# Relational and attention graph layers with fusion, gating and final normalization

A Trainium2 kernel in raw Bass, and a series of changes to it. Each change is traced through the code, then its result is given.

For each layer and each tile of 128 nodes, the Pool engine gathers table rows into the buffers slots["A"], slots["B"], slots["t8"] and slots["t7"], eight or up to seven rows per node at a time. For each such group the vector engine forms logits under a running maximum, the scalar engine exponentiates them into wgt and into the last column of zx, and the vector engine multiplies rows into zx and reduces them into acc, while another reduce builds the relation sum rel. At the end of a tile end_tile forms hr and hg, and the tensor engine transposes, fuses and gates them and computes the next layer's table rows. Semaphores order the engines: s_landed reports gathers, s_free hands buffers back, and s_logit, s_wgt, s_wcol, s_acc and s_h2 link the steps, each compared with a counter that every engine keeps for itself.

## The inputs

The reference program's inputs, by name, type and shape:

~~~text
x: float32 [3125, 128]
src: int32 [103125]
dst: int32 [103125]
edge_type_16: int32 [103125]
edge_weight: float32 [103125]
L0_gnn_W_rel: float32 [3, 16, 128, 128]
L0_gnn_b_rel: float32 [3, 128]
L0_gnn_W_loop: float32 [3, 128, 128]
L0_gnn_W_gat: float32 [3, 128, 128]
L0_gnn_attn_l: float32 [3, 4, 32]
L0_gnn_attn_r: float32 [3, 4, 32]
L0_gnn_b_gat: float32 [3, 128]
L0_gnn_W_fuse: float32 [256, 128]
L0_gnn_b_fuse: float32 [128]
L0_gnn_W_gate: float32 [129, 128]
L0_gnn_b_gate: float32 [128]
~~~

## The kernel

This version passes the check below. Parts that the changes do not touch are left out, as marked.

~~~python
from contextlib import ExitStack
import concourse.bass as bass
from concourse import mybir
ALU = mybir.AluOpType
ACT = mybir.ActivationFunctionType
AX = mybir.AxisListType
F32 = mybir.dt.float32
BF16 = mybir.dt.bfloat16
I32 = mybir.dt.int32
U32 = mybir.dt.uint32
P = 128
PAIR = 16
BLOCK = 64
ELL = BLOCK + PAIR
NEG = -1.0e30
LEAST = -1.0e37
SLOPE = 0.2
EPS = 1e-5
def gnn_kernel(nc, x, src, dst, etype, eweight, W_rel, b_rel, W_loop, W_gat, attn_l, attn_r, b_gat,
               W_fuse, b_fuse, W_gate, b_gate, out):
    N, D = x.shape
    E = src.shape[0]
    L, R = W_rel.shape[0], W_rel.shape[1]
    H, DH = attn_l.shape[1], attn_l.shape[2]
    assert D == P and H * DH == D
    T = -(-N // P)
    NP_ = T * P
    EP = 125
    EC = E // EP
    assert EP * EC == E
    ROW = 2 * D + H
    NULL = NP_ * R
    EX = DH + 1
    M_START, M_CNT, M_ID, M_ER = 0, 1, 2, 4
    M_LOOP = M_ER + H
    M_X = M_LOOP + D
    META = M_X + D
    ZW = D + H + H + D
    HB = 25
    assert EC % (3 * HB) == 0 and T % 2 == 1
    RC = R // 4
    assert RC * D == 512
    LOWER_BY = 16 * BLOCK // 2
    LO = 64
    HI = NP_ // LO
    CLS = P
    CONSTS = 17
    ROUNDS = EC // (3 * HB)
    ER_AHEAD = T - 2 * ROUNDS
    assert ER_AHEAD == 3 and ROUNDS % 2 == 1 and T > ROUNDS + 8
    assert HI == 2 * T and T <= HB
    with ExitStack() as ctx:
        def sb(name, shape, dt=F32):
            return ctx.enter_context(nc.sbuf_tensor(name, shape, dt))
        def ps(name, shape):
            return ctx.enter_context(nc.psum_tensor(name, shape, F32))
        def sem(name):
            return ctx.enter_context(nc.semaphore(name))
        def dram(name, shape, dt=F32):
            return nc.dram_tensor(name, shape, dt).ap()
# ... lines 61 to 114 left out
        HUB = T + 1
# ... lines 116 to 127 left out
        PAIRS = (HB + 1) // 2
        W = PAIRS * LO + HI * HB // 2
# ... lines 130 to 151 left out
        GROUPS = dict(A=8, B=8, t8=8, t7=7)
        PIECES = dict(t4=4, t2=2, t1=1)
        GA = ("A", "B", "t8", *PIECES)
        GK = dict(GROUPS, **PIECES)
        TAIL = GA[2:]
# ... lines 157 to 170 left out
        blk_start = sb("blk_start", [P, 1])
        blk_left = sb("blk_left", [P, 1])
        blk_start_u = sb("blk_start_u", [P, 1], U32)
        blk_f = sb("blk_f", [P, 2, ELL])
        er_cur = sb("er_cur", [P, 1, H])
        raw = sb("raw", [P, 9, H])
        leaky = sb("leaky", [P, 9, H])
        top = sb("top", [P, 1, H])
        peak = sb("peak", [P, 1, H])
        logit = sb("logit", [P, 9, H])
        zx = sb("zx", [P, 9, H, EX])
        acc = sb("acc", [P, H, EX])
        rel = sb("rel", [P, D])
        rden = sb("rden", [P, H, 1])
        hg = sb("hg", [P, H, DH])
        hr = sb("hr", [P, D])
        hrT = sb("hrT", [P, P])
        hgT = sb("hgT", [P, P])
        hc = sb("hc", [P, P])
        th = sb("th", [P, P])
        y = sb("y", [P, D])
        yo = [sb(f"yo{i}", [P, D]) for i in range(2)]
        stats = sb("stats", [P, 6])
        mv = sb("mv", [P, 2])
        ve = sb("ve", [P, 1])
        nv = sb("newton", [P, 2])
        nv_i = sb("newton_i", [P, 1], I32)
        ps_rel = ps("ps_rel", [P, 512])
        ps_gat = ps("ps_gat", [P, 512])
        ps_mix = ps("ps_mix", [P, 512])
        ps_z = ps("ps_z", [P, 512])
        ps_tab = [ps(f"ps_tab{i}", [P, 512]) for i in range(2)]
        ps_cnt = ps("ps_cnt", [P, 512])
        ps_xT = [ps_rel[:, 0:P]] * 2 + [ps_mix[:, 0:P]] * 2
        mix = [ps_mix[:, 128 * i:128 * i + 128] for i in range(4)]
        rel_part = ps_rel[:, 0:D]
        wgt = ps_cnt[:, 0:9 * H].rearrange("p (k h o) -> p k h o", h=H, o=1)
        s_const = sem("const_ready")
        s_wload = sem("weights_loaded")
        s_wrload = sem("first_relation_weights_loaded")
        s_bload = sem("biases_loaded")
        s_dload = sem("dst_loaded")
        s_eload = sem("edges_loaded")
        s_ewload = sem("edge_weights_loaded")
        s_xload = sem("x_loaded_to_meta")
        s_xin = [sem(f"xin{i}_loaded") for i in range(4)]
        s_xin_used = [sem(f"xin{i}_used") for i in range(4)]
        s_xT_ps = sem("xT_in_psum")
# ... lines 219 to 274 left out
        s_landed = {b: sem(f"slots_{b}_landed") for b in GA[:2]}
        s_blk_ld = sem("block_fetched")
        s_landed |= {b: sem(f"slots_{b}_landed") for b in GA[2:]}
        s_lowered = sem("landed_counts_lowered")
        s_free = {b: sem(f"slots_{b}_free") for b in GROUPS}
        s_tile = sem("tile_started")
        s_raw = sem("raw_logits_ready")
        s_top = sem("running_top_ready")
        s_leaky = sem("leaky_ready")
        s_peak = sem("peak_ready")
        s_keep = sem("top_kept")
        s_logit = sem("logits_ready")
        s_part = sem("relation_part_summed")
        s_wgt = sem("weights_ready")
        s_wcol = sem("weight_columns_ready")
        s_scaled = sem("sums_rescaled")
        s_acc = sem("sums_updated")
        s_rden = sem("denominators_inverted")
        s_h2 = sem("node_sums_ready")
        s_T_ps = sem("node_sums_transposed")
        s_T = sem("transposed_sums_ready")
        s_fuse = sem("fused_in_psum")
        s_hc = sem("fused_ready")
        s_gate_ps = sem("gate_in_psum")
        s_th = sem("gate_ready")
        s_id = sem("ids_staged")
        s_norm = sem("norm_step")
        s_gated = sem("gating_step")
        s_yo = sem("normed_ready")
        s_out = sem("output_saved")
        def bc(ap, n):
            return ap.rearrange("p (o f) -> p o f", o=1).to_broadcast([ap.shape[0], n, ap.shape[1]])
        def bc_last(ap, n):
            return ap.rearrange("p (f o) -> p f o", o=1).to_broadcast([ap.shape[0], ap.shape[1], n])
        def counter(eng, name, value):
            reg = eng.alloc_register(name)
            eng.reg_mov(reg, value)
            return reg
        def pair_loops(eng, first, pairs, in_first, n_lowered, n_land, pair):
            with eng.If(in_first > first):
                with eng.Fori(first, in_first):
                    pair(hub=False)
            with eng.If(pairs > BLOCK // PAIR):
                left = counter(eng, f"left_{nc.next_id()}", 0)
                blocks = counter(eng, f"blocks_{nc.next_id()}", 0)
                now = counter(eng, f"now_{nc.next_id()}", 0)
                low = counter(eng, f"low_{nc.next_id()}", 0)
                eng.reg_sub(left, pairs, BLOCK // PAIR)
                eng.reg_sub(blocks, pairs, 1)
                eng.reg_alu(blocks, blocks, (BLOCK // PAIR).bit_length() - 1, ALU.logical_shift_right)
                with eng.Fori(0, eng.snap(blocks, min_val=1, max_val=E // BLOCK)):
                    eng.wait_ge(s_lowered, n_lowered)
                    eng.reg_add(n_lowered, n_lowered, 1)
                    for b in ("A", "B"):
                        eng.reg_sub(low, n_land[b], LOWER_BY)
                        eng.reg_alu(n_land[b], low, 16 * GK[b], ALU.max)
                    eng.reg_alu(now, left, BLOCK // PAIR, ALU.min)
                    eng.reg_sub(left, left, now)
                    with eng.Fori(0, eng.snap(now, min_val=1, max_val=BLOCK // PAIR)):
                        pair(hub=True)
        def load_slots(eng, t):
            n = eng.value_load(tile_slots[0:1, bass.ds(t, 1)], min_val=PAIR, max_val=E)
            pairs = counter(eng, f"pairs_{nc.next_id()}", 0)
            in_first = counter(eng, f"in_first_{nc.next_id()}", 0)
            eng.reg_alu(pairs, n, PAIR.bit_length() - 1, ALU.logical_shift_right)
            eng.reg_alu(in_first, pairs, BLOCK // PAIR, ALU.min)
            return n, eng.snap(pairs, min_val=1, max_val=E // PAIR), eng.snap(in_first, min_val=1, max_val=BLOCK // PAIR)
        def tail_groups(eng, n, group):
            for b, mask in (("t8", 8), ("t7", 7)):
                has = counter(eng, f"has_{nc.next_id()}", 0)
                eng.reg_alu(has, n, mask, ALU.bitwise_and)
                with eng.If(eng.snap(has, min_val=0, max_val=mask) > 0):
                    group(b)
        def pieces(eng, n, run):
            for b, K in PIECES.items():
                has = counter(eng, f"has_{nc.next_id()}", 0)
                eng.reg_alu(has, n, K, ALU.bitwise_and)
                with eng.If(eng.snap(has, min_val=0, max_val=K) > 0):
                    run(b)
        block = ctx.enter_context(nc.Block())
        @block.sync
        def _(sp):
# ... lines 357 to 380 left out
            def load_tile(t, k):
                sp.reg_add(n_used[k], n_used[k], 1)
                sp.wait_ge(s_xin_used[k], n_used[k])
                if isinstance(t, int) and t == T - 1:
                    sp.dma_start(xin[k][0:N - t * P, :], x[t * P:N, :]).then_inc(s_xin[k], 16)
                else:
                    sp.dma_start(xin[k][:], x[bass.ds(t * P, P), :]).then_inc(s_xin[k], 16)
            def save_rows(t, k):
                to = table[0][bass.ds(t * (P * R), P * R), :].rearrange("(p r) f -> p (r f)", r=R)
# ... lines 390 to 396 left out
            def table_turn(t, k):
                if not (isinstance(t, int) and t >= T - 2):
                    load_tile(t + 2, 2 + k)
                save_rows(t, k)
            def round_(i, k):
                if not (isinstance(i, int) and i == ROUNDS - 1):
                    load_tile(2 * i + ER_AHEAD + 2, 1)
                    load_tile(2 * i + ER_AHEAD + 3, 0)
                table_turn(i, k)
# ... lines 406 to 423 left out
            sp.dma_start(meta_nat[:, 0:T - 1, M_X:META], x[0:(T - 1) * P, :].rearrange("(t p) d -> p t d", p=P)
                         ).then_inc(s_xload, 16)
            sp.dma_start(meta_nat[0:N - (T - 1) * P, T - 1, M_X:META], x[(T - 1) * P:N, :]).then_inc(s_xload, 16)
            for i in range(ROUNDS - 3, ROUNDS):
                round_(i, i % 2)
# ... lines 429 to 434 left out
        def _(pool):
# ... lines 436 to 455 left out
            g.memset(null_row[:, 0:2 * D], 0.0).then_inc(s_const, 1)
            g.memset(null_row[:, 2 * D:ROW], NEG).then_inc(s_const, 1)
            g.iota(meta_nat[:, :, M_ID], [[P, T]], base=0, channel_multiplier=1,
                   allow_small_or_imprecise_dtypes=True).then_inc(s_const, 1)
# ... lines 460 to 471 left out
            with pool.If(bad > 0):
# ... lines 473 to 483 left out
                with pool.Fori(0, EC) as c:
                    at = c * EP
                    pool.dma_start(sort_key[:], edge_cells[bass.ds(at, EP), :].bitcast(U32)).then_inc(s_sort_ld, 16)
                    pool.dma_start(sort_val[:], edge_rows_raw[bass.ds(at, EP), :]).then_inc(s_sort_ld, 16)
                    pool.dma_start(sort_keys[:], edge_cells[bass.ds(at, EP), :].bitcast(U32).rearrange("c o -> o c")
                                   .to_broadcast([EP, EP])).then_inc(s_sort_ld, 16)
                    pool.wait_ge(s_sort_ld, n_ld)
                    pool.reg_add(n_ld, n_ld, 48)
# ... lines 492 to 516 left out
            by_rank = meta_ranked[:].rearrange("(t p) f -> p t f", p=P)
            pool.dma_start(meta[:, :, 0:M_ER], by_rank[:, :, 0:M_ER]).then_inc(s_meta_head, 16)
            pool.dma_start(meta[:, :, M_ER:META], by_rank[:, :, M_ER:META]).then_inc(s_meta, 16)
            pool.wait_ge(s_meta_cols, 3)
            for t in range(T):
                pool.indirect_dma_start(
                    out=ell[:, t, :], out_offset=None, in_=edge_rows[:],
                    in_offset=bass.IndirectOffsetOnAxis(ap=start_u[:, t:t + 1], axis=0)).then_inc(s_ell, 16)
            pool.wait_ge(s_slots_col, 1)
            pool.dma_start(tile_slots_dram[:], tile_slots_col[:]).then_inc(s_slots_saved, 16)
# ... lines 527 to 542 left out
            def free(b):
                pool.wait_ge(s_free[b], n_free[b])
                pool.reg_add(n_free[b], n_free[b], 1)
            def gather(l, b, indices):
                for k in range(GK[b]):
                    pool.indirect_dma_start(
                        out=slots[b][:, k, :], out_offset=None, in_=table[l % 2],
                        in_offset=bass.IndirectOffsetOnAxis(ap=indices[:, k:k + 1], axis=0)
                    ).then_inc(s_landed[b], 16)
            def gather_hub(l, b):
                K = GK[b]
                pool.reg_add(at_now, at, 0)
                here = pool.snap(at_now, min_val=0, max_val=(HUB + 1) * ELL - K)
                g.tensor_copy(stage_hub[b][:].bitcast(I32), ell_flat[:, bass.ds(here, K)]).then_inc(s_staged, 1)
                pool.reg_add(at, at, K)
                pool.wait_ge(s_staged, n_staged)
                pool.reg_add(n_staged, n_staged, 1)
                gather(l, b, stage_hub[b])
            def next_block(t, first):
                def done():
                    pool.wait_ge(s_blk, n_blk)
                    pool.reg_add(n_blk, n_blk, 1)
# ... lines 565 to 616 left out
            def tile(l, t):
                n, pairs, in_first = load_slots(pool, t)
                pool.wait_ge(s_head, n_head)
                pool.reg_add(n_head, n_head, 1)
                free("A")
                gather(l, "A", stage_head[:, 0:8])
                if not isinstance(t, int):
                    with pool.If(t > 1):
                        store_tile(l, last=False)
                free("B")
                gather(l, "B", stage_head[:, 8:16])
                with pool.If(in_first > 1):
                    with pool.Fori(1, in_first):
                        for b in ("A", "B"):
                            pool.wait_ge(s_mid[b], n_mid[b])
                            pool.reg_add(n_mid[b], n_mid[b], 1)
                            free(b)
                            gather(l, b, stage_mid[b])
                for b in ("A", "B"):
                    pool.reg_add(n_mid[b], n_mid[b], 1)
                with pool.If(pairs > BLOCK // PAIR):
                    now = counter(pool, f"pool_now{nc.next_id()}", 0)
                    blocks = counter(pool, f"pool_blocks{nc.next_id()}", 0)
                    pool.reg_sub(left, pairs, BLOCK // PAIR)
                    pool.reg_sub(blocks, pairs, 1)
                    pool.reg_alu(blocks, blocks, (BLOCK // PAIR).bit_length() - 1, ALU.logical_shift_right)
                    with pool.Fori(0, pool.snap(blocks, min_val=1, max_val=E // BLOCK)) as b:
                        next_block(t, b < 1)
                        pool.reg_mov(at, HUB * ELL)
                        pool.reg_alu(now, left, BLOCK // PAIR, ALU.min)
                        pool.reg_sub(left, left, now)
                        with pool.Fori(0, pool.snap(now, min_val=1, max_val=BLOCK // PAIR)):
                            for b in ("A", "B"):
                                free(b)
                                gather_hub(l, b)
                pool.wait_ge(s_tail, n_tail)
                pool.reg_add(n_tail, n_tail, 1)
                for is_hub, run in ((pairs > BLOCK // PAIR, lambda b: gather_hub(l, b)),
                                    (pairs <= BLOCK // PAIR, lambda b: gather(l, b, stage_tail[b]))):
                    with pool.If(is_hub):
                        tail_groups(pool, n, lambda b: (free(b), pieces(pool, n, run) if b == "t7" else run(b)))
# ... lines 658 to 673 left out
        def _(act):
# ... lines 675 to 677 left out
            def evacuate_chunk(k, c):
                act.wait_ge(s_chunk[c], n_tab)
                s.activation(rows[k][:, c * RC:(c + 1) * RC, 0:D],
                             ps_tab[c % 2][:].rearrange("p (r f) -> p r f", r=RC), ACT.Copy
                             ).then_inc(s_bank[(c + 2) % 4], 1)
            def evacuate_rest(k, meta_col):
                for c in range(2, 4):
                    evacuate_chunk(k, c)
                s.activation(meta_col, ps_z[:, D + H:ZW].rearrange("p (o f) -> p o f", o=1), ACT.Copy
                             ).then_inc(s_rows, 1)
                act.reg_add(n_tab, n_tab, 1)
# ... lines 689 to 694 left out
            def transposed_x(k):
                act.wait_ge(s_xT_ps, n_xT)
                s.activation(hT[k][:], ps_xT[k], ACT.Copy).then_inc(s_hT[k], 1)
                act.reg_add(n_xT, n_xT, 1)
            def natural_er(t, k):
                transposed_x(k)
                act.wait_ge(s_er_ps, n_er)
                s.activation(meta_nat[:, bass.ds(t, 1), M_ER:M_X],
                             ps_gat[:, 0:H + D].rearrange("p (o f) -> p o f", o=1), ACT.Copy).then_inc(s_er, 1)
                act.reg_add(n_er, n_er, 1)
            def natural_rows(k, next_x=False):
                for j in range(2):
                    if j == 1 and next_x:
                        transposed_x(3 - k)
                    act.wait_ge(s_saved[k][j], n_saved[k])
                    for c in (2 * j, 2 * j + 1):
                        evacuate_chunk(k, c)
                    if j == 0:
                        act.wait_ge(s_z_ps, n_tab)
                    s.activation(rows[k][:, j * R // 2:(j + 1) * R // 2, D:ROW], bc(ps_z[:, 0:D + H], R // 2),
                                 ACT.Copy).then_inc((s_half, s_rows)[j], 1)
                act.reg_add(n_saved[k], n_saved[k], 16)
                act.reg_add(n_tab, n_tab, 1)
            def round_(i, k):
                natural_er(2 * i + ER_AHEAD, 1)
                transposed_x(2 + k)
                natural_er(2 * i + ER_AHEAD + 1, 0)
                natural_rows(k)
# ... lines 723 to 739 left out
            n_e = counter(act, "act_epi", 1)
            def group(K):
                act.wait_ge(s_logit, n_g)
                s.activation(wgt[:, 8 - K:9, :, 0], logit[:, 8 - K:9, :], ACT.Exp).then_inc(s_wgt, 1)
                s.activation(zx[:, 8 - K:8, :, DH], logit[:, 8 - K:8, :], ACT.Exp).then_inc(s_wcol, 1)
                act.reg_add(n_g, n_g, 1)
            def transposed(l):
                act.wait_ge(s_T_ps, n_e)
                s.activation(hrT[:], mix[0], ACT.Identity, bias=brel[:, l:l + 1])
                s.activation(hgT[:], mix[1], ACT.Identity, bias=bgat[:, l:l + 1]).then_inc(s_T, 1)
            def fused(l):
                if l < L - 1:
                    act.wait_ge(s_fuse, n_e)
                if l == 0:
                    s.activation(hc[:], mix[2], ACT.Identity, bias=bfuse[:]).then_inc(s_hc, 1)
                elif l < L - 1:
                    s.activation(hT[0][:], mix[2], ACT.Relu, bias=bfuse[:]).then_inc(s_hT[0], 1)
            def gate_and_half_table(l, last=False):
                if l == 0:
                    act.wait_ge(s_gate_ps, n_e0)
# ... lines 760 to 769 left out
                act.reg_add(n_e, n_e, 1)
            def rest_of_table(l, t, last=False):
                if l < L - 1:
                    evacuate_rest(last, meta[:, bass.ds(t, 1), M_ER:M_X])
            n_e0 = counter(act, "act_epi0", 1)
            n_stored = counter(act, "act_stored", 16)
            def tile(l, t, previous):
                n, pairs, _ = load_slots(act, t)
                group(8)
                if previous is not None:
                    transposed(l)
                    fused(l)
                group(8)
                split = previous is not None and l < L - 1
                if previous is not None:
                    gate_and_half_table(l)
                if split:
                    with act.If(pairs > 1):
                        group(8)
                    rest_of_table(l, previous)
                    with act.If(pairs > 1):
                        group(8)
                first = 2 if split else 1
                with act.If(pairs > first):
                    with act.Fori(first, pairs):
                        group(8)
                        group(8)
                tail_groups(act, n, lambda b: group(GK[b]))
# ... lines 798 to 813 left out
        def _(pe):
            n_tab = counter(pe, "pe_tab", 1)
            def z_product(l, k, width):
                pe.wait_ge(s_rows, n_tab)
                pe.matmul(ps_z[:, 0:width], hT[k][:], wz[:, l, 0:width], start=True, stop=True).then_inc(s_z_ps, 1)
            def table_products(l, k, hT_count, width=ZW, mid=None, chunks=range(4)):
                if chunks[0] == 0:
                    pe.wait_ge(s_hT[k], hT_count)
# ... lines 822 to 839 left out
            def transpose_x(k):
                pe.wait_ge(s_xin[k], n_xin[k])
                pe.reg_add(n_xin[k], n_xin[k], 16)
                pe.transpose(ps_xT[k], xin[k][:], ident[:]).then_inc(s_xT_ps, 1)
            def transposed_x(k):
                pe.wait_ge(s_hT[k], n_hT[k])
                pe.sem_inc(s_xin_used[k], 1)
            def natural_er(k):
                transposed_x(k)
                pe.wait_ge(s_er, n_er)
                pe.reg_add(n_er, n_er, 1)
                pe.matmul(ps_gat[:, 0:H + D], hT[k][:], wz[:, 0, D + H:ZW], start=True, stop=True
                          ).then_inc(s_er_ps, 1)
                pe.reg_add(n_hT[k], n_hT[k], 1)
            def natural_rows(k, next_x=False):
                transposed_x(2 + k)
                table_products(0, 2 + k, n_hT[2 + k], D + H, mid=(lambda: transpose_x(3 - k)) if next_x else None)
                pe.reg_add(n_hT[2 + k], n_hT[2 + k], 1)
# ... lines 858 to 892 left out
            pe.matmul(hist, zeros_bf[0:EP, 0:2 * LO], zeros_bf[0:EP, 0:2 * HI], start=False, stop=True,
                      skip_group_check=True).then_inc(s_hist, 1)
            pe.wait_ge(s_cnt, 1)
            halves = counts[:].rearrange("p (t o) c -> p c o t", o=2)
            pe.matmul(ps_rel[:, 0:T], lo_to_node[0][0][:], halves[:, 0, 0], start=True, stop=False)
            pe.matmul(ps_rel[:, 0:T], lo_to_node[1][0][:], halves[:, 1, 0], start=False, stop=False)
            pe.matmul(ps_rel[:, 0:T], lo_to_node[0][1][:], halves[:, 0, 1], start=False, stop=False)
            pe.matmul(ps_rel[:, 0:T], lo_to_node[1][1][:], halves[:, 1, 1], start=False, stop=True).then_inc(s_deg_nat, 1)
            pe.wait_ge(s_cls, 1)
            pe.wait_ge(s_er, T + 1)
            for t in range(T):
                mm = pe.matmul(ps_gat[:, t:t + 1], oh_cls[:, :, t], values[:, 1, 0:1], start=True, stop=True)
            mm.then_inc(s_cls_ps, 1)
            natural_rows(1, next_x=True)
            pe.wait_ge(s_deg, 1)
# ... lines 908 to 918 left out
            for c in range(-(-T // 4)):
# ... lines 920 to 926 left out
                pe.matmul(place, ones[:], diag[c % 2][:, 0:len(tiles)], start=False, stop=True,
                          skip_group_check=True).then_inc(s_place_ps, 1)
            LAST = 4
            with pe.Fori(0, (T - ROUNDS - 2 - LAST) // 2):
                natural_rows(1, next_x=True)
                natural_rows(0, next_x=True)
            pe.wait_ge(s_meta_cols, 3)
            pe.transpose(ps_cnt[0:T, 0:P], cnt_r[:], ident[:]).then_inc(s_deg_ps, 1)
            with pe.Fori(0, (LAST - 2) // 2):
                natural_rows(1, next_x=True)
                natural_rows(0, next_x=True)
            natural_rows(1, next_x=True)
            natural_rows(0)
            pe.wait_ge(s_bload, 16 * (5 + 3 * L))
            pe.wait_ge(s_slots, 16)
            n_e = counter(pe, "pe_epi", 1)
            n_e0 = counter(pe, "pe_epi0", 1)
            def transpose_sums(l):
                pe.wait_ge(s_h2, n_h)
                pe.transpose(mix[0], hr[:], ident[:])
                pe.transpose(mix[1], hg[:].rearrange("p h c -> p (h c)"), ident[:]).then_inc(s_T_ps, 1)
            def fuse(l):
                pe.wait_ge(s_T, n_e)
                if l < L - 1:
                    pe.matmul(mix[2], wfuse[:, 0], hrT[:], start=True, stop=False)
                    pe.matmul(mix[2], wfuse[:, 1], hgT[:], start=False, stop=True).then_inc(s_fuse, 1)
                else:
                    pe.matmul(mix[2], ones[0:1, :], bfuse_row[:], start=True, stop=False)
                    pe.matmul(mix[2], hrT[:], wfuse[:, 0], start=False, stop=False)
                    pe.matmul(mix[2], hgT[:], wfuse[:, 1], start=False, stop=True).then_inc(s_fuse, 1)
            def gate(l):
                if l == 0:
                    pe.wait_ge(s_hc, n_e0)
                    pe.matmul(mix[3], wgate[:], hc[:], start=True, stop=True).then_inc(s_gate_ps, 1)
            def half_table(l):
                if l < L - 1:
                    table_products(l + 1, 0, n_hT[0], chunks=range(2))
            def rest_of_table(l):
                if l < L - 1:
                    table_products(l + 1, 0, n_hT[0], chunks=range(2, 4))
                    pe.reg_add(n_hT[0], n_hT[0], 1)
                if l == 0:
                    pe.reg_add(n_e0, n_e0, 1)
                pe.reg_add(n_e, n_e, 1)
            n_h = counter(pe, "pe_h2", 2)
            def tile(l):
                transpose_sums(l)
                pe.reg_add(n_h, n_h, 1)
                fuse(l)
                gate(l)
                half_table(l)
                rest_of_table(l)
            for l in range(L):
                with pe.Fori(0, T):
                    tile(l)
        @block.vector
        def _(dve):
            v = nc.vector
            done = 0
            def step(ins):
                nonlocal done
                done += 1
                ins.then_inc(s_v, 1)
                dve.wait_ge(s_v, done)
            dve.wait_ge(s_const, CONSTS)
            v.tensor_copy(upper_bf[:], upper[:])
            v.tensor_copy(values[:], bc_last(iota_row[:], HB))
# ... lines 994 to 1015 left out
            def fold(l):
                nonlocal folded
                for i in range(2):
                    folded += 1
                    v.tensor_tensor(attn_tmp[:], wz[:, l, 0:D], attn[:, i, l], ALU.mult).then_inc(s_fold, 1)
                    dve.wait_ge(s_fold, folded)
                    r = v.tensor_reduce(wz[:, l, D + i * H:D + (i + 1) * H],
# ... lines 1023 to 1039 left out
            dve.wait_ge(s_eload, 16 * 5)
            v.scalar_tensor_tensor(src_i[:], src_i[:], float(R), typ_i[:], ALU.mult, ALU.add).then_inc(s_edge_rows, 1)
            dve.wait_ge(s_deg_nat, 1)
            step(v.tensor_copy(degree[:], ps_rel[:, 0:T]))
# ... lines 1044 to 1049 left out
            step(v.tensor_tensor(dst_next[:], dst_i[:], dst_next[:], ALU.is_gt))
            v.tensor_reduce(unsorted_f[0:EP, :], dst_next[:], AX.X, ALU.add).then_inc(s_uns_in, 1)
            dve.wait_ge(s_cls_ps, 1)
            step(v.tensor_copy(cls_count[:], ps_gat[:, 0:T]))
            v.tensor_tensor_scan(cls_cum[:], ones[:, 0:T], cls_count[:], 0.0, ALU.mult, ALU.add
                                 ).then_inc(s_cls_cum, 1)
            dve.wait_ge(s_ewload, 16)
            v.tensor_reduce(wsum[0:EP, 0:1], ew[:], AX.X, ALU.add).then_inc(s_tws, 1)
            dve.wait_ge(s_above_ps, 1)
            step(v.tensor_copy(cls_above[:], ps_gat[:, 64:65]))
# ... lines 1060 to 1062 left out
            def diagonals(c):
                tiles = chunks[c]
                v.tensor_tensor(diag[c % 2][:, 0:len(tiles)], bc(ident[:], len(tiles)),
                                bc_last(cls_base[:, tiles[0]:tiles[-1] + 1], CLS), ALU.mult).then_inc(s_diag, 1)
            diagonals(0)
            diagonals(1)
# ... lines 1069 to 1085 left out
            step(v.tensor_scalar(gate_bias[:], bgate[:, 1:2], tw_mean[:], bgate[:, 0:1], ALU.mult, ALU.add))
            v.tensor_scalar(gate_bias[:], gate_bias[:], 0.5, None, ALU.mult).then_inc(s_gbias, 1)
            for l in range(1, L):
                fold(l)
            dve.wait_ge(s_uns, 1)
            bad = dve.value_load(unsorted_i[0:1, 0:1], min_val=0, max_val=1)
            with dve.If(bad > 0):
                n_ld = counter(dve, "v_sort_ld", 48)
                n_cur = counter(dve, "v_sort_cur", 16)
                n_c = counter(dve, "v_sort_c", 1)
                def sort_step(ins):
                    ins.then_inc(s_sort_c, 1)
                    dve.wait_ge(s_sort_c, n_c)
                    dve.reg_add(n_c, n_c, 1)
# ... lines 1100 to 1119 left out
            dve.wait_ge(s_meta_head, 16)
            v.tensor_copy(start_u[:], meta[:, :, M_START]).then_inc(s_meta_cols, 1)
            v.tensor_copy(id_u[:], meta[:, :, M_ID]).then_inc(s_meta_cols, 1)
            v.tensor_copy(cnt_r[:], meta[:, :, M_CNT]).then_inc(s_meta_cols, 1)
            dve.wait_ge(s_deg_ps, 1)
            step(v.tensor_reduce(tile_slots_f[:], ps_cnt[0:T, 0:P], AX.X, ALU.max))
# ... lines 1126 to 1133 left out
            v.tensor_copy(stage_head[:].bitcast(I32), ell[:, 0, 0:PAIR]).then_inc(s_head, 1)
            for b in "AB":
                v.memset(stage_mid[b][:].bitcast(I32), 0).then_inc(s_mid[b], 1)
            for b in TAIL[1:]:
                v.memset(stage_tail[b][:].bitcast(I32), 0)
            v.memset(slots["t7"], 0.0)
            v.memset(stage_tail["t8"][:].bitcast(I32), 0).then_inc(s_tail, 1)
            dve.wait_ge(s_ell_ok, 2)
            v.memset(acc[:], 0.0).then_inc(s_acc, 1)
            dve.wait_ge(s_slots, 16)
            dve.wait_ge(s_meta, 16)
            dve.sem_inc(s_h2, 1)
            for b in GROUPS:
                dve.sem_inc(s_free[b], 1)
            n_land = {b: counter(dve, f"v_land_{b}", 16 * GK[b]) for b in GA}
            n_g = counter(dve, "v_group", 1)
            n_t = counter(dve, "v_tile", 1)
            n_lowered = counter(dve, "v_lowered", 1)
            n_norm = counter(dve, "v_norm", 1)
            n_e = counter(dve, "v_epi", 1)
            n_out = counter(dve, "v_out", 16)
            ell_flat = ell[:].rearrange("p t j -> p (t j)")
            n_head = counter(dve, "v_head", 1)
            n_mid = {b: counter(dve, f"v_mid_{b}", 1) for b in "AB"}
            n_tail = counter(dve, "v_tail_staged", 1)
            n_stored = counter(dve, "v_stored", 16)
# ... lines 1160 to 1162 left out
            def copy_indices(to, at, K):
                here = dve.snap(at, min_val=0, max_val=(T + 1) * ELL - K)
                return v.tensor_copy(to.bitcast(I32), ell_flat[:, bass.ds(here, K)])
            def stage_mids(b):
                dve.wait_ge(s_mid[b], n_mid[b])
                dve.reg_add(n_mid[b], n_mid[b], 1)
                copy_indices(stage_mid[b][:], mid_at, 8).then_inc(s_mid[b], 1)
                dve.reg_add(mid_at, mid_at, 8)
            def stage_tails(t, n, in_first):
                dve.wait_ge(s_tail, n_tail)
                dve.reg_add(n_tail, n_tail, 1)
                for b, K in [(b, GK[b]) for b in TAIL]:
                    dve.reg_alu(piece_at, n, PAIR - 2 * K, ALU.bitwise_and)
                    dve.reg_alu(piece_at, piece_at, dve.snap(in_first * PAIR + t * ELL), ALU.add)
                    copy_indices(stage_tail[b][:], piece_at, K)
                v.memset(slots["t7"][:, :, 0:D], 0.0)
                v.memset(slots["t7"][:, :, 2 * D:ROW], LEAST).then_inc(s_tail, 1)
            def stage_next_head(t):
                dve.wait_ge(s_head, n_head)
                dve.reg_add(n_head, n_head, 1)
                v.tensor_copy(stage_head[:].bitcast(I32), ell_flat[:, bass.ds((t + 1) * ELL, PAIR)]).then_inc(s_head, 1)
            def stage_ids(l, t, last=False):
                if not last:
                    dve.wait_ge(s_stored, n_stored)
                if l < L - 1:
                    dve.reg_add(n_stored, n_stored, 16)
                elif not last:
                    dve.wait_ge(s_out, n_id_out)
                    dve.reg_add(n_id_out, n_id_out, 16)
                v.tensor_copy(stage_id[last][:].bitcast(I32), id_u[:, bass.ds(t, 1)].bitcast(I32)).then_inc(s_id, 1)
            def group(b, stage=False, n_slots=None, meanwhile=None, first=False):
                K = GK[b]
                lo = 8 - K
                def landed(b):
                    dve.wait_ge(s_landed[b], n_land[b])
                    dve.reg_add(n_land[b], n_land[b], 16 * GK[b])
                if b == "t7":
                    dve.wait_ge(s_tail, n_tail)
                    pieces(dve, n_slots, landed)
                else:
                    landed(b)
                if stage:
                    stage_mids(b)
                dve.wait_ge(s_acc, n_g)
                v.tensor_tensor(raw[:, lo:8], slots[b][:, :, 2 * D:ROW], er_cur[:].to_broadcast([P, K, H]), ALU.add
                                ).then_inc(s_raw, 1)
                dve.wait_ge(s_raw, n_g)
                v.tensor_reduce(top[:, 0], raw[:, lo:9].rearrange("p k h -> p h k"), AX.X, ALU.max
                                ).then_inc(s_top, 1)
                v.scalar_tensor_tensor(leaky[:, lo:9], raw[:, lo:9], SLOPE, raw[:, lo:9], ALU.mult, ALU.max
                                       ).then_inc(s_leaky, 1)
                dve.wait_ge(s_top, n_g)
                v.scalar_tensor_tensor(peak[:], top[:], SLOPE, top[:], ALU.mult, ALU.max).then_inc(s_peak, 1)
                dve.wait_ge(s_leaky, n_g)
                v.tensor_copy(raw[:, 8:9], top[:]).then_inc(s_keep, 1)
                dve.wait_ge(s_peak, n_g)
                v.tensor_tensor(logit[:, lo:9], leaky[:, lo:9], peak[:].to_broadcast([P, K + 1, H]), ALU.subtract
                                ).then_inc(s_logit, 1)
                v.tensor_reduce(rel[:] if first else rel_part, slots[b][:, :, 0:D].rearrange("p k d -> p d k"), AX.X,
                                ALU.add).then_inc(s_part, 1)
                dve.wait_ge(s_keep, n_g)
                dve.wait_ge(s_wgt, n_g)
                v.tensor_tensor(zx[:, lo:8, :, 0:DH], slots[b][:, :, D:2 * D].rearrange("p k (h c) -> p k h c", h=H),
                                wgt[:, lo:8].to_broadcast([P, K, H, DH]), ALU.mult).then_inc(s_free[b], 1)
                v.tensor_tensor(zx[:, 8], acc[:], wgt[:, 8].to_broadcast([P, H, EX]), ALU.mult
                                ).then_inc(s_scaled, 1)
                if not first:
                    dve.wait_ge(s_part, n_g)
                    v.tensor_tensor(rel[:], rel[:], rel_part, ALU.add)
                if meanwhile:
                    meanwhile()
                dve.wait_ge(s_scaled, n_g)
                dve.wait_ge(s_wcol, n_g)
                v.tensor_reduce(acc[:], zx[:, lo:9].rearrange("p k h e -> p h e k"), AX.X, ALU.add
                                ).then_inc(s_acc, 1)
                dve.reg_add(n_g, n_g, 1)
            def start_tile(t):
                v.tensor_copy(er_cur[:], meta[:, bass.ds(t, 1), M_ER:M_LOOP])
                v.memset(raw[:, 8:9], LEAST).then_inc(s_tile, 1)
                dve.wait_ge(s_tile, n_t)
                dve.reg_add(n_t, n_t, 1)
            def end_tile(t):
                dve.wait_ge(s_acc, n_g)
                v.reciprocal(rden[:], acc[:, :, DH:EX]).then_inc(s_rden, 1)
                v.tensor_tensor(hr[:], rel[:], meta[:, bass.ds(t, 1), M_LOOP:M_X].rearrange("p o f -> p (o f)"),
                                ALU.add)
                dve.wait_ge(s_rden, n_rd)
                dve.reg_add(n_rd, n_rd, 1)
                v.tensor_tensor(hg[:], acc[:, :, 0:DH], rden[:].to_broadcast([P, H, DH]), ALU.mult
                                ).then_inc(s_h2, 1)
            n_rd = counter(dve, "v_rden", 1)
            def norm_step(ins):
                ins.then_inc(s_norm, 1)
                dve.wait_ge(s_norm, n_norm)
                dve.reg_add(n_norm, n_norm, 1)
            def epilogue(l, t, last=False):
                if l == 0:
                    dve.wait_ge(s_th, n_e)
                    v.scalar_tensor_tensor(th[:], th[:], 1.0, hc[:], ALU.add, ALU.mult).then_inc(s_gated, 1)
                    dve.wait_ge(s_gated, n_e)
                    v.tensor_scalar(hT[0][:], th[:], 0.5, 0.0, ALU.mult, ALU.max).then_inc(s_hT[0], 1)
                    dve.reg_add(n_e, n_e, 1)
                elif l == L - 1:
                    for _ in range(3):
                        norm_step(v.tensor_scalar(nv[:, 1:2], nv[:, 0:1], nv[:, 0:1], ve[:], ALU.mult, ALU.mult))
                        norm_step(v.tensor_scalar(nv[:, 1:2], nv[:, 1:2], -0.5, 1.5, ALU.mult, ALU.add))
                        norm_step(v.tensor_tensor(nv[:, 0:1], nv[:, 0:1], nv[:, 1:2], ALU.mult))
                    if not last:
                        dve.wait_ge(s_out, n_out)
                        dve.reg_add(n_out, n_out, 16)
                    v.tensor_scalar(yo[last][:], y[:], mv[:, 0:1], nv[:, 0:1], ALU.subtract, ALU.mult).then_inc(s_yo, 1)
            def norm_statistics(l, t):
                if l == L - 1:
# ... lines 1276 to 1283 left out
                    norm_step(v.tensor_scalar(nv[:, 0:1].bitcast(I32), nv_i[:], -1.0, float(0x5f3759df),
                                              ALU.mult, ALU.add))
            n_f = counter(dve, "v_fuse", (L - 1) * T + 1)
            def between(l, t, previous):
                stage_next_head(t)
                if previous is not None:
                    stage_ids(l, previous)
                    norm_statistics(l, previous)
            def tile(l, t, previous):
                n, pairs, in_first = load_slots(dve, t)
                start_tile(t)
                dve.reg_mov(mid_at, t * ELL + PAIR)
                group("A", stage=True, meanwhile=lambda: stage_tails(t, n, in_first), first=True)
                group("B", stage=True, meanwhile=lambda: between(l, t, previous))
                if previous is not None:
                    epilogue(l, previous)
                pair_loops(dve, 1, pairs, in_first, n_lowered, n_land,
                           lambda hub: (group("A", not hub), group("B", not hub)))
                tail_groups(dve, n, lambda b: group(b, n_slots=n))
                end_tile(t)
            for l in range(L):
                if l:
                    dve.wait_ge(s_rows, T + 1 + l * T)
                tile(l, 0, None)
                with dve.Fori(1, T) as t:
# ... lines 1309 to 1312 left out
_INS = ['x', 'src', 'dst', 'edge_type_16', 'edge_weight', 'L0_gnn_W_rel', 'L0_gnn_b_rel', 'L0_gnn_W_loop',
        'L0_gnn_W_gat', 'L0_gnn_attn_l', 'L0_gnn_attn_r', 'L0_gnn_b_gat', 'L0_gnn_W_fuse', 'L0_gnn_b_fuse',
        'L0_gnn_W_gate', 'L0_gnn_b_gate']
def kernel(**inputs):
# ... lines 1317 to 1321 left out
    for name in _INS:
        a = _np.ascontiguousarray(inputs[name])
        arrays[f"in_{name}"] = a
        args.append(nc.dram_tensor(f"in_{name}", a.shape, mybir.dt.from_np(a.dtype), kind="ExternalInput").ap())
    out = nc.dram_tensor("out", inputs["x"].shape, F32, kind="ExternalOutput").ap()
# ... lines 1327 to 1330 left out
~~~

## The check

Each version is built for the chip and then run in the instruction-level simulator with its race detector on. The run must end, and the outputs must be finite and agree with the reference within bounds. A version can fail by a data race (a PSUM bank conflict among them), a semaphore race, a deadlock, NaN or inf, wrong values, a read of memory that it has not written, or a refusal by the build. The simulator fills memory that was never written with NaN and refuses most reads of bytes that still belong to an earlier tile.

## Change 1, to the kernel above

~~~diff
--- before.py
+++ after.py
@@ -287,7 +287,9 @@
         s_part = sem("relation_part_summed")
         s_wgt = sem("weights_ready")
         s_wcol = sem("weight_columns_ready")
+        s_zx = sem("weighted_z_ready")
         s_scaled = sem("sums_rescaled")
+        s_gat = sem("group_sum_ready")
         s_acc = sem("sums_updated")
         s_rden = sem("denominators_inverted")
         s_h2 = sem("node_sums_ready")
@@ -939,8 +941,27 @@
             natural_rows(0)
             pe.wait_ge(s_bload, 16 * (5 + 3 * L))
             pe.wait_ge(s_slots, 16)
+            n_land = {b: counter(pe, f"pe_land_{b}", 16 * GK[b]) for b in GA}
+            n_g = counter(pe, "pe_group", 1)
             n_e = counter(pe, "pe_epi", 1)
             n_e0 = counter(pe, "pe_epi0", 1)
+            n_lowered = counter(pe, "pe_lowered", 1)
+            for b in GROUPS:
+                pe.sem_inc(s_free[b], 1)
+            def group(b, mid=None):
+                K = GK[b]
+                if mid:
+                    mid()
+                pe.wait_ge(s_wcol, n_g)
+                zs = zx[:].rearrange("p k h e -> p k (h e)")
+                W = H * EX
+                for k in range(K):
+                    mm = pe.matmul(ps_gat[:, 0:W], ident[:], zs[:, 8 - K + k, :], start=(k == 0),
+                                   stop=(k == K - 1))
+                    if k == 0:
+                        mm.then_inc(s_free[b], 1)
+                mm.then_inc(s_gat, 1)
+                pe.reg_add(n_g, n_g, 1)
             def transpose_sums(l):
                 pe.wait_ge(s_h2, n_h)
                 pe.transpose(mix[0], hr[:], ident[:])
@@ -968,17 +989,38 @@
                 if l == 0:
                     pe.reg_add(n_e0, n_e0, 1)
                 pe.reg_add(n_e, n_e, 1)
-            n_h = counter(pe, "pe_h2", 2)
-            def tile(l):
+            n_h = counter(pe, "pe_h2", 1)
+            def tile(l, t, previous):
+                n, pairs, in_first = load_slots(pe, t)
+                split = previous and l < L - 1
+                if previous:
+                    group("A", mid=lambda: transpose_sums(l))
+                    fuse(l)
+                    group("B", mid=lambda: gate(l))
+                    half_table(l)
+                    if split:
+                        with pe.If(in_first > 1):
+                            group("A")
+                    rest_of_table(l)
+                    if split:
+                        with pe.If(in_first > 1):
+                            group("B")
+                else:
+                    group("A")
+                    group("B")
+                pair_loops(pe, 2 if split else 1, pairs, in_first, n_lowered, n_land,
+                           lambda hub: (group("A"), group("B")))
+                tail_groups(pe, n, group)
+                pe.reg_add(n_h, n_h, 1)
+            for l in range(L):
+                tile(l, 0, False)
+                with pe.Fori(1, T) as t:
+                    tile(l, t, True)
                 transpose_sums(l)
-                pe.reg_add(n_h, n_h, 1)
                 fuse(l)
                 gate(l)
                 half_table(l)
                 rest_of_table(l)
-            for l in range(L):
-                with pe.Fori(0, T):
-                    tile(l)
         @block.vector
         def _(dve):
             v = nc.vector
@@ -1143,8 +1185,6 @@
             dve.wait_ge(s_slots, 16)
             dve.wait_ge(s_meta, 16)
             dve.sem_inc(s_h2, 1)
-            for b in GROUPS:
-                dve.sem_inc(s_free[b], 1)
             n_land = {b: counter(dve, f"v_land_{b}", 16 * GK[b]) for b in GA}
             n_g = counter(dve, "v_group", 1)
             n_t = counter(dve, "v_tile", 1)
@@ -1223,17 +1263,17 @@
                 dve.wait_ge(s_keep, n_g)
                 dve.wait_ge(s_wgt, n_g)
                 v.tensor_tensor(zx[:, lo:8, :, 0:DH], slots[b][:, :, D:2 * D].rearrange("p k (h c) -> p k h c", h=H),
-                                wgt[:, lo:8].to_broadcast([P, K, H, DH]), ALU.mult).then_inc(s_free[b], 1)
-                v.tensor_tensor(zx[:, 8], acc[:], wgt[:, 8].to_broadcast([P, H, EX]), ALU.mult
+                                wgt[:, lo:8].to_broadcast([P, K, H, DH]), ALU.mult).then_inc(s_zx, 1)
+                v.tensor_tensor(acc[:], acc[:], wgt[:, 8].to_broadcast([P, H, EX]), ALU.mult
                                 ).then_inc(s_scaled, 1)
+                if meanwhile:
+                    meanwhile()
                 if not first:
                     dve.wait_ge(s_part, n_g)
                     v.tensor_tensor(rel[:], rel[:], rel_part, ALU.add)
-                if meanwhile:
-                    meanwhile()
                 dve.wait_ge(s_scaled, n_g)
-                dve.wait_ge(s_wcol, n_g)
-                v.tensor_reduce(acc[:], zx[:, lo:9].rearrange("p k h e -> p h e k"), AX.X, ALU.add
+                dve.wait_ge(s_gat, n_g)
+                v.tensor_tensor(acc[:], acc[:], ps_gat[:, 0:H * EX].rearrange("p (h e) -> p h e", h=H), ALU.add
                                 ).then_inc(s_acc, 1)
                 dve.reg_add(n_g, n_g, 1)
             def start_tile(t):
~~~

The change moves the sum of the weighted rows in zx from the vector engine's reduce to identity matmuls into ps_gat, and moves the increments of s_free to the tensor engine. Two things are to be checked: whether group's matmuls read zx[:, lo:8, :, 0:DH] only after the vector engine's multiply has written it, and whether s_free[b] rises only once that multiply has finished reading slots[b].

The scalar engine's `group` writes wgt with s_wgt and then `zx[:, 8 - K:8, :, DH]` with s_wcol; both stand behind s_logit alone. After s_logit the vector engine still has a reduce over 8 * 128 values of slots[b] queued ahead of the multiply that fills `zx[:, lo:8, :, 0:DH]`. That multiply increments s_zx, but the matmuls stand behind `pe.wait_ge(s_wcol, n_g)` only.

Each matmul reads `zs[:, 8 - K + k, :]`, a whole row of H * EX values. In the first group, s_wcol can reach 1 while the vector engine is still in its reduce. Of each head's DH + 1 values only the last has then been written, and zx has no earlier contents. The matmul reads bytes of zx that were never written.

The increment of s_free[b] sits on the k == 0 matmul, behind the same single wait, so it too can rise while the multiply reads slots[b]. That second fault needs a later gather into the same buffer; the first group's read of zx comes before any such gather.

Verdict: it reads memory that it has not written, or goes out of bounds.

Result: the version read memory that it had not written, or went out of bounds.

~~~text
RuntimeError: Attempt to read data for sbuf tensor zx (id: 112) accessed memory that's partially uninitialized
~~~

## Change 2, to the kernel above

~~~diff
--- before.py
+++ after.py
@@ -1244,7 +1244,7 @@
             def end_tile(t):
                 dve.wait_ge(s_acc, n_g)
                 v.reciprocal(rden[:], acc[:, :, DH:EX]).then_inc(s_rden, 1)
-                v.tensor_tensor(hr[:], rel[:], meta[:, bass.ds(t, 1), M_LOOP:M_X].rearrange("p o f -> p (o f)"),
+                v.tensor_tensor(hr[:], ps_rel[:, 0:D], meta[:, bass.ds(t, 1), M_LOOP:M_X].rearrange("p o f -> p (o f)"),
                                 ALU.add)
                 dve.wait_ge(s_rden, n_rd)
                 dve.reg_add(n_rd, n_rd, 1)
@@ -1293,7 +1293,7 @@
                 n, pairs, in_first = load_slots(dve, t)
                 start_tile(t)
                 dve.reg_mov(mid_at, t * ELL + PAIR)
-                group("A", stage=True, meanwhile=lambda: stage_tails(t, n, in_first), first=True)
+                group("A", stage=True, meanwhile=lambda: stage_tails(t, n, in_first))
                 group("B", stage=True, meanwhile=lambda: between(l, t, previous))
                 if previous is not None:
                     epilogue(l, previous)
~~~

The change makes end_tile read the relation sum from ps_rel[:, 0:D] instead of rel, and no longer passes first=True to a tile's first group. Two things are to be checked: whether rel has been written before the first addition that reads it, and whether ps_rel[:, 0:D] holds the sum over all of the tile's groups when end_tile reads it.

The line `rel = sb("rel", [P, D])` only allocates. The reduce picks its destination by `rel[:] if first else rel_part`, and the diff removes first=True from the call for a tile's "A". The calls for "B", for the pairs and for the tails do not pass it either, so every reduce now goes to rel_part.

In the first group of the first tile the branch `if not first:` is therefore taken. Its wait on s_part orders rel_part, and then `v.tensor_tensor(rel[:], rel[:], rel_part, ALU.add)` reads 128 columns of rel that hold nothing yet. That is a read of unwritten memory.

The other place fails as well. The reduce overwrites ps_rel[:, 0:D] in each group and adds nothing to it. A tile has at least 16 slots, so with "A" and "B" alone end_tile finds only the eight rows of "B". That comes after the first addition, so rel is met first. On a chip the garbage in rel would reach nothing, since hr no longer reads it; the lost sums would be wrong values.

Verdict: it reads memory that it has not written, or goes out of bounds.

Result: the version read memory that it had not written, or went out of bounds.

~~~text
RuntimeError: Attempt to read data for sbuf tensor rel (id: 114) accessed memory that's uninitialized
~~~

## Change 3, to the kernel above

~~~diff
--- before.py
+++ after.py
@@ -287,7 +287,9 @@
         s_part = sem("relation_part_summed")
         s_wgt = sem("weights_ready")
         s_wcol = sem("weight_columns_ready")
+        s_zx = sem("weighted_z_ready")
         s_scaled = sem("sums_rescaled")
+        s_gat = sem("group_sum_ready")
         s_acc = sem("sums_updated")
         s_rden = sem("denominators_inverted")
         s_h2 = sem("node_sums_ready")
@@ -939,8 +941,28 @@
             natural_rows(0)
             pe.wait_ge(s_bload, 16 * (5 + 3 * L))
             pe.wait_ge(s_slots, 16)
+            n_land = {b: counter(pe, f"pe_land_{b}", 16 * GK[b]) for b in GA}
+            n_g = counter(pe, "pe_group", 1)
             n_e = counter(pe, "pe_epi", 1)
             n_e0 = counter(pe, "pe_epi0", 1)
+            n_lowered = counter(pe, "pe_lowered", 1)
+            for b in GROUPS:
+                pe.sem_inc(s_free[b], 1)
+            def group(b, mid=None):
+                K = GK[b]
+                if mid:
+                    mid()
+                pe.wait_ge(s_zx, n_g)
+                pe.wait_ge(s_wcol, n_g)
+                zs = zx[:].rearrange("p k h e -> p k (h e)")
+                W = H * EX
+                for k in range(K):
+                    mm = pe.matmul(ps_gat[:, 0:W], ident[:], zs[:, 8 - K + k, :], start=(k == 0),
+                                   stop=(k == K - 1))
+                    if k == 0:
+                        mm.then_inc(s_free[b], 1)
+                mm.then_inc(s_gat, 1)
+                pe.reg_add(n_g, n_g, 1)
             def transpose_sums(l):
                 pe.wait_ge(s_h2, n_h)
                 pe.transpose(mix[0], hr[:], ident[:])
@@ -968,17 +990,38 @@
                 if l == 0:
                     pe.reg_add(n_e0, n_e0, 1)
                 pe.reg_add(n_e, n_e, 1)
-            n_h = counter(pe, "pe_h2", 2)
-            def tile(l):
+            n_h = counter(pe, "pe_h2", 1)
+            def tile(l, t, previous):
+                n, pairs, in_first = load_slots(pe, t)
+                split = previous and l < L - 1
+                if previous:
+                    group("A", mid=lambda: transpose_sums(l))
+                    fuse(l)
+                    group("B", mid=lambda: gate(l))
+                    half_table(l)
+                    if split:
+                        with pe.If(in_first > 1):
+                            group("A")
+                    rest_of_table(l)
+                    if split:
+                        with pe.If(in_first > 1):
+                            group("B")
+                else:
+                    group("A")
+                    group("B")
+                pair_loops(pe, 2 if split else 1, pairs, in_first, n_lowered, n_land,
+                           lambda hub: (group("A"), group("B")))
+                tail_groups(pe, n, group)
+                pe.reg_add(n_h, n_h, 1)
+            for l in range(L):
+                tile(l, 0, False)
+                with pe.Fori(1, T) as t:
+                    tile(l, t, True)
                 transpose_sums(l)
-                pe.reg_add(n_h, n_h, 1)
                 fuse(l)
                 gate(l)
                 half_table(l)
                 rest_of_table(l)
-            for l in range(L):
-                with pe.Fori(0, T):
-                    tile(l)
         @block.vector
         def _(dve):
             v = nc.vector
@@ -1143,8 +1186,6 @@
             dve.wait_ge(s_slots, 16)
             dve.wait_ge(s_meta, 16)
             dve.sem_inc(s_h2, 1)
-            for b in GROUPS:
-                dve.sem_inc(s_free[b], 1)
             n_land = {b: counter(dve, f"v_land_{b}", 16 * GK[b]) for b in GA}
             n_g = counter(dve, "v_group", 1)
             n_t = counter(dve, "v_tile", 1)
@@ -1223,17 +1264,17 @@
                 dve.wait_ge(s_keep, n_g)
                 dve.wait_ge(s_wgt, n_g)
                 v.tensor_tensor(zx[:, lo:8, :, 0:DH], slots[b][:, :, D:2 * D].rearrange("p k (h c) -> p k h c", h=H),
-                                wgt[:, lo:8].to_broadcast([P, K, H, DH]), ALU.mult).then_inc(s_free[b], 1)
-                v.tensor_tensor(zx[:, 8], acc[:], wgt[:, 8].to_broadcast([P, H, EX]), ALU.mult
+                                wgt[:, lo:8].to_broadcast([P, K, H, DH]), ALU.mult).then_inc(s_zx, 1)
+                v.tensor_tensor(acc[:], acc[:], wgt[:, 8].to_broadcast([P, H, EX]), ALU.mult
                                 ).then_inc(s_scaled, 1)
+                if meanwhile:
+                    meanwhile()
                 if not first:
                     dve.wait_ge(s_part, n_g)
                     v.tensor_tensor(rel[:], rel[:], rel_part, ALU.add)
-                if meanwhile:
-                    meanwhile()
                 dve.wait_ge(s_scaled, n_g)
-                dve.wait_ge(s_wcol, n_g)
-                v.tensor_reduce(acc[:], zx[:, lo:9].rearrange("p k h e -> p h e k"), AX.X, ALU.add
+                dve.wait_ge(s_gat, n_g)
+                v.tensor_tensor(acc[:], acc[:], ps_gat[:, 0:H * EX].rearrange("p (h e) -> p h e", h=H), ALU.add
                                 ).then_inc(s_acc, 1)
                 dve.reg_add(n_g, n_g, 1)
             def start_tile(t):
~~~

The change replaces the vector engine's reduce over zx with identity matmuls into ps_gat that wait on s_zx and s_wcol, and moves the increments of s_free to the tensor engine. Two things are to be checked: whether zx and ps_gat are each rewritten only after their last read, and whether the tensor engine's sequence of group, fuse, gate and table products never waits on work queued behind it.

The multiply into zx carries s_zx and the scalar engine's column DH carries s_wcol; the matmuls wait for both at n_g. The last matmul increments s_gat, and matmuls complete in program order (the Trainium skill, "TensorE: Matmul & The Clock Gate"), so s_gat also ends every read of zx. The addition into acc waits for s_gat and increments s_acc, which starts at 1. The next group's `dve.wait_ge(s_acc, n_g)` thus precedes both writers of zx, the scalar engine's through s_logit, and precedes the next matmul into ps_gat through s_zx. Neither buffer is rewritten early. s_free[b] rises on a matmul behind s_zx, and the vector engine's reduce over slots[b] stands ahead of the multiply that raises s_zx.

With a previous tile the tensor engine runs transposes, "A", fuse, gate, "B", half_table. The scalar engine finishes its first group(8) before it waits for s_T_ps, which is issued ahead of the s_zx wait. s_fuse follows "A", and s_hc precedes the second group(8). Since in_first is min(pairs, 4), `in_first > 1` equals `pairs > 1`, so the split groups agree. transpose_sums in tile 1 waits for s_h2 >= 2: the initial increment plus tile 0's end_tile. half_table waits for s_hT[0], which in layer 0 the vector engine's epilogue raises after its group "B", whose matmuls are queued ahead of half_table. None of these waits names work queued behind it.

Verdict: it passes the check.

Result: the version passed the check.

## Change 4, on top of change 3

This one passes the check and is taken as given; some later changes start from it.

~~~diff
--- before.py
+++ after.py
@@ -180,7 +180,6 @@
         logit = sb("logit", [P, 9, H])
         zx = sb("zx", [P, 9, H, EX])
         acc = sb("acc", [P, H, EX])
-        rel = sb("rel", [P, D])
         rden = sb("rden", [P, H, 1])
         hg = sb("hg", [P, H, DH])
         hr = sb("hr", [P, D])
@@ -203,7 +202,6 @@
         ps_cnt = ps("ps_cnt", [P, 512])
         ps_xT = [ps_rel[:, 0:P]] * 2 + [ps_mix[:, 0:P]] * 2
         mix = [ps_mix[:, 128 * i:128 * i + 128] for i in range(4)]
-        rel_part = ps_rel[:, 0:D]
         wgt = ps_cnt[:, 0:9 * H].rearrange("p (k h o) -> p k h o", h=H, o=1)
         s_const = sem("const_ready")
         s_wload = sem("weights_loaded")
@@ -284,7 +282,6 @@
         s_peak = sem("peak_ready")
         s_keep = sem("top_kept")
         s_logit = sem("logits_ready")
-        s_part = sem("relation_part_summed")
         s_wgt = sem("weights_ready")
         s_wcol = sem("weight_columns_ready")
         s_zx = sem("weighted_z_ready")
@@ -948,8 +945,20 @@
             n_lowered = counter(pe, "pe_lowered", 1)
             for b in GROUPS:
                 pe.sem_inc(s_free[b], 1)
-            def group(b, mid=None):
+            def group(b, first=False, mid=None, n_slots=None):
                 K = GK[b]
+                def relation_sum(b):
+                    pe.wait_ge(s_landed[b], n_land[b])
+                    pe.reg_add(n_land[b], n_land[b], 16 * GK[b])
+                    if first:
+                        pe.wait_ge(s_h2, n_h)
+                    for k in range(GK[b]):
+                        pe.matmul(ps_rel[:, 0:D], ident[:], slots[b][:, k, 0:D], start=first and k == 0,
+                                  stop=True, skip_group_check=True)
+                if b == "t7":
+                    pieces(pe, n_slots, relation_sum)
+                else:
+                    relation_sum(b)
                 if mid:
                     mid()
                 pe.wait_ge(s_zx, n_g)
@@ -995,7 +1004,7 @@
                 n, pairs, in_first = load_slots(pe, t)
                 split = previous and l < L - 1
                 if previous:
-                    group("A", mid=lambda: transpose_sums(l))
+                    group("A", first=True, mid=lambda: transpose_sums(l))
                     fuse(l)
                     group("B", mid=lambda: gate(l))
                     half_table(l)
@@ -1007,11 +1016,11 @@
                         with pe.If(in_first > 1):
                             group("B")
                 else:
-                    group("A")
+                    group("A", first=True)
                     group("B")
                 pair_loops(pe, 2 if split else 1, pairs, in_first, n_lowered, n_land,
                            lambda hub: (group("A"), group("B")))
-                tail_groups(pe, n, group)
+                tail_groups(pe, n, lambda b: group(b, n_slots=n))
                 pe.reg_add(n_h, n_h, 1)
             for l in range(L):
                 tile(l, 0, False)
@@ -1259,8 +1268,6 @@
                 dve.wait_ge(s_peak, n_g)
                 v.tensor_tensor(logit[:, lo:9], leaky[:, lo:9], peak[:].to_broadcast([P, K + 1, H]), ALU.subtract
                                 ).then_inc(s_logit, 1)
-                v.tensor_reduce(rel[:] if first else rel_part, slots[b][:, :, 0:D].rearrange("p k d -> p d k"), AX.X,
-                                ALU.add).then_inc(s_part, 1)
                 dve.wait_ge(s_keep, n_g)
                 dve.wait_ge(s_wgt, n_g)
                 v.tensor_tensor(zx[:, lo:8, :, 0:DH], slots[b][:, :, D:2 * D].rearrange("p k (h c) -> p k h c", h=H),
@@ -1269,9 +1276,6 @@
                                 ).then_inc(s_scaled, 1)
                 if meanwhile:
                     meanwhile()
-                if not first:
-                    dve.wait_ge(s_part, n_g)
-                    v.tensor_tensor(rel[:], rel[:], rel_part, ALU.add)
                 dve.wait_ge(s_scaled, n_g)
                 dve.wait_ge(s_gat, n_g)
                 v.tensor_tensor(acc[:], acc[:], ps_gat[:, 0:H * EX].rearrange("p (h e) -> p h e", h=H), ALU.add
@@ -1285,7 +1289,7 @@
             def end_tile(t):
                 dve.wait_ge(s_acc, n_g)
                 v.reciprocal(rden[:], acc[:, :, DH:EX]).then_inc(s_rden, 1)
-                v.tensor_tensor(hr[:], rel[:], meta[:, bass.ds(t, 1), M_LOOP:M_X].rearrange("p o f -> p (o f)"),
+                v.tensor_tensor(hr[:], ps_rel[:, 0:D], meta[:, bass.ds(t, 1), M_LOOP:M_X].rearrange("p o f -> p (o f)"),
                                 ALU.add)
                 dve.wait_ge(s_rden, n_rd)
                 dve.reg_add(n_rd, n_rd, 1)
@@ -1334,7 +1338,7 @@
                 n, pairs, in_first = load_slots(dve, t)
                 start_tile(t)
                 dve.reg_mov(mid_at, t * ELL + PAIR)
-                group("A", stage=True, meanwhile=lambda: stage_tails(t, n, in_first), first=True)
+                group("A", stage=True, meanwhile=lambda: stage_tails(t, n, in_first))
                 group("B", stage=True, meanwhile=lambda: between(l, t, previous))
                 if previous is not None:
                     epilogue(l, previous)
~~~

## Change 5, on top of change 3

~~~diff
--- before.py
+++ after.py
@@ -1186,6 +1186,8 @@
             dve.wait_ge(s_slots, 16)
             dve.wait_ge(s_meta, 16)
             dve.sem_inc(s_h2, 1)
+            for b in GROUPS:
+                dve.sem_inc(s_free[b], 1)
             n_land = {b: counter(dve, f"v_land_{b}", 16 * GK[b]) for b in GA}
             n_g = counter(dve, "v_group", 1)
             n_t = counter(dve, "v_tile", 1)
~~~

The change adds one initial increment of s_free[b] for each entry of GROUPS on the vector engine, beside the one the tensor engine makes. Two things are to be checked: whether s_free[b] reaches n_free[b] only after the last read of the rows that the next gather into slots[b] overwrites, and whether s_landed[b] at n_land[b] still means that exactly the awaited gather has landed.

In the version it starts from, `pe.sem_inc(s_free[b], 1)` is the increment that lets the first gather into a buffer through. A group's matmuls need landed rows, so none of them can supply it; Pool's count for the first `free("A")` is therefore 1, and it grows by one per gather. The diff adds a second initial increment from the vector engine. The tensor engine's follows waits on s_bload and s_slots, the vector engine's waits on s_slots and s_meta, and neither waits for the other. Pool's first wait on s_free["A"] can be met by either engine: a semaphore race, at the first use of slots["A"].

The surplus would harm a chip too. s_free["A"] stands at 2 before any group's matmul, so the second gather into slots["A"] can pass while the first rows are still being read.

The landing count can break with it. One gather into "A" makes 8 * 16 = 128 increments. With two in flight on one semaphore, which Pool's hub loop then allows, the awaited count can be made up of parts of both, as the Trainium skill states in "DMA: Bandwidth & Descriptors". Pool's first wait precedes all of this.

Verdict: it fails with a semaphore race.

Result: the version failed with a semaphore race.

~~~text
SemaphoreRace: Pool (I-641) waits for semaphore $198 slots_A_free >= 1, which can be met by DVE (I-6916) (incremented it to 1) and also by PE (I-5371) (incremented it to 2): on hardware the wait may pass after either.
~~~

## Change 6, on top of change 4

~~~diff
--- before.py
+++ after.py
@@ -1225,8 +1225,8 @@
                     dve.reg_alu(piece_at, n, PAIR - 2 * K, ALU.bitwise_and)
                     dve.reg_alu(piece_at, piece_at, dve.snap(in_first * PAIR + t * ELL), ALU.add)
                     copy_indices(stage_tail[b][:], piece_at, K)
-                v.memset(slots["t7"][:, :, 0:D], 0.0)
-                v.memset(slots["t7"][:, :, 2 * D:ROW], LEAST).then_inc(s_tail, 1)
+                ins = v.memset(slots["t7"][:, :, 2 * D:ROW], LEAST)
+                ins.then_inc(s_tail, 1)
             def stage_next_head(t):
                 dve.wait_ge(s_head, n_head)
                 dve.reg_add(n_head, n_head, 1)
@@ -1240,7 +1240,7 @@
                     dve.wait_ge(s_out, n_id_out)
                     dve.reg_add(n_id_out, n_id_out, 16)
                 v.tensor_copy(stage_id[last][:].bitcast(I32), id_u[:, bass.ds(t, 1)].bitcast(I32)).then_inc(s_id, 1)
-            def group(b, stage=False, n_slots=None, meanwhile=None, first=False):
+            def group(b, stage=False, n_slots=None, meanwhile=None):
                 K = GK[b]
                 lo = 8 - K
                 def landed(b):
~~~

The change drops stage_tails' memset of slots["t7"][:, :, 0:D], keeps the LEAST memset with its s_tail increment, and removes the parameter first from the vector engine's group. Two things are to be checked: whether every read of slots["t7"][:, :, 0:D] touches only rows gathered for the current tile, and whether the s_tail increment still follows every stage_tail copy and the LEAST fill.

The tensor engine reads columns 0:D of slots only in relation_sum. For "t7" it goes through `pieces(pe, n_slots, relation_sum)`, which takes t4, t2 or t1 only when that bit of n is set, and each piece first waits for s_landed[b] at n_land[b]. gather writes whole rows, `slots[b][:, k, :]`, under the same bits. The vector engine's group reads `2 * D:ROW` for raw and `D:2 * D` for zx. The dropped memset thus fed no read. Rows not gathered still carry LEAST in `2 * D:ROW`, so their weights vanish, and the initial `v.memset(slots["t7"], 0.0)` keeps columns D:2 * D finite.

The four copy_indices calls into stage_tail stand before the LEAST memset in the vector queue. That queue is strict FIFO (the Trainium skill, "PSUM — Partial Sum Buffer"), and the version it starts from raises s_tail behind the same copies on the same memset. s_tail is raised by the memset, so it covers the copies and the fill. It still rises once per tile, matching n_tail. The parameter first is used nowhere in the body and passed by no call to the vector engine's group, so its removal changes no instruction.

Verdict: it passes the check.

Result: the version passed the check.

## Change 7, on top of change 4

~~~diff
--- before.py
+++ after.py
@@ -1195,6 +1195,8 @@
             dve.wait_ge(s_slots, 16)
             dve.wait_ge(s_meta, 16)
             dve.sem_inc(s_h2, 1)
+            for b in GROUPS:
+                dve.sem_inc(s_free[b], 1)
             n_land = {b: counter(dve, f"v_land_{b}", 16 * GK[b]) for b in GA}
             n_g = counter(dve, "v_group", 1)
             n_t = counter(dve, "v_tile", 1)
@@ -1225,8 +1227,8 @@
                     dve.reg_alu(piece_at, n, PAIR - 2 * K, ALU.bitwise_and)
                     dve.reg_alu(piece_at, piece_at, dve.snap(in_first * PAIR + t * ELL), ALU.add)
                     copy_indices(stage_tail[b][:], piece_at, K)
-                v.memset(slots["t7"][:, :, 0:D], 0.0)
-                v.memset(slots["t7"][:, :, 2 * D:ROW], LEAST).then_inc(s_tail, 1)
+                ins = v.memset(slots["t7"][:, :, 2 * D:ROW], LEAST)
+                ins.then_inc(s_tail, 1)
             def stage_next_head(t):
                 dve.wait_ge(s_head, n_head)
                 dve.reg_add(n_head, n_head, 1)
@@ -1240,7 +1242,7 @@
                     dve.wait_ge(s_out, n_id_out)
                     dve.reg_add(n_id_out, n_id_out, 16)
                 v.tensor_copy(stage_id[last][:].bitcast(I32), id_u[:, bass.ds(t, 1)].bitcast(I32)).then_inc(s_id, 1)
-            def group(b, stage=False, n_slots=None, meanwhile=None, first=False):
+            def group(b, stage=False, n_slots=None, meanwhile=None):
                 K = GK[b]
                 lo = 8 - K
                 def landed(b):
~~~

The change adds an initial increment of s_free[b] on the vector engine for each entry of GROUPS, drops stage_tails' memset of slots["t7"][:, :, 0:D], and removes group's parameter first there. Two things are to be checked: whether every read of slots["t7"][:, :, 0:D] touches only rows gathered for the current tile, and whether s_free[b] reaches n_free[b] only after the last read of slots[b].

The tensor engine's relation_sum reaches "t7" through pieces: t4, t2 and t1 are read only when their bit of n is set and after s_landed[b]. The vector engine's group reads `D:2 * D` and `2 * D:ROW`. No read depends on the dropped memset of 0:D, and first has no use left in the body. This place holds.

s_free has one initial increment from the tensor engine in the version it starts from, and then one per group from the k == 0 matmul into ps_gat. The diff adds a second initial increment in the vector engine's program, behind its wait on s_meta. The tensor engine's stands behind s_bload and s_slots, and neither waits for the other, so the two are unordered. Pool's first `free("A")` asks for 1, the count that a lone initial increment satisfies, and either engine can now supply it. That is a semaphore race at Pool's first wait for slots["A"].

A chip would be harmed as well. With s_free["A"] at 2 before any group, the second `free("A")` passes at once, and its gather can overwrite rows that the relation matmuls or the multiply into zx have yet to read.

Verdict: it fails with a semaphore race.

Result: the version failed with a semaphore race.

~~~text
SemaphoreRace: Pool (I-641) waits for semaphore $198 slots_A_free >= 1, which can be met by DVE (I-7622) (incremented it to 1) and also by PE (I-5371) (incremented it to 2): on hardware the wait may pass after either.
~~~
